# A change to a kernel

A Trainium2 kernel in raw Bass for eight cores. Each change is traced through the code before it is run; then its result is given, and at the end why.

## The inputs

The reference program's inputs, by name, type and shape, before any split over the cores:

~~~text
L0_attn_x: float32 [8, 2048, 1024]
L0_attn_Wq: float32 [1024, 1024]
L0_attn_Wk: float32 [1024, 1024]
L0_attn_Wv: float32 [1024, 1024]
L0_attn_Wo: float32 [1024, 1024]
L0_ffn_ln_gamma: float32 [1024]
L0_ffn_ln_beta: float32 [1024]
L0_ffn_fc1_q: int32 [1024, 4096]
L0_ffn_fc1_scales: float32 [8, 4096]
L0_ffn_fc1_bias: float32 [4096]
L0_ffn_fc2_q: int32 [4096, 1024]
L0_ffn_fc2_scales: float32 [32, 1024]
L0_ffn_fc2_bias: float32 [1024]
~~~

## The kernel

This version passes the check below. Parts that the changes do not touch are left out, as marked.

~~~python
import numpy as np
from contextlib import ExitStack
import concourse.bass as bass
import concourse.mybir as mybir
from concourse.bass_utils import run_bass_kernel_spmd
F32 = mybir.dt.float32
BF16 = mybir.dt.bfloat16
I32 = mybir.dt.int32
AF = mybir.ActivationFunctionType
ALU = mybir.AluOpType
P = 128
T = 2048
D = 1024
FF = 4096
TB = 512
NTB = 4
NP = 8
NU = 32
NFB = 16
# ... lines 20 to 37 left out
WO_O = 8192
RW_N = 19456
FW_O = [0, 8192]
# ... lines 41 to 54 stand in the diff
    if _p % 2 == 0:
        CHUNKS += [("v", _p // 2, 0), ("v", _p // 2, 1)]
CHUNKS += [("o", _j, 0) for _j in range(8)]
CI = {c: i for i, c in enumerate(CHUNKS)}
NCH = len(CHUNKS)
def cast_slots():
    out = {u: [] for u in range(NU)}
# ... lines 62 to 72 left out
def build_nc():
    nc = bass.Bass("TRN2", target_bir_lowering=False)
    def dram(nm, shape, dt=F32, kind="ExternalInput"):
        return nc.dram_tensor(nm, shape, dt, kind=kind).ap()
    x_in = dram("x_in", [T, D])
    xt = dram("xt", [D, T])
    wq = dram("wq", [NP, P, 1024])
    wk = dram("wk", [NP, P, 1024])
    wv = dram("wv", [4, P, 2048])
    wo = dram("wo", [8, P, 1024])
    fc1q = dram("fc1q", [NFB, P, 2048], I32)
    fc2q = dram("fc2q", [NFB, P, 2048], I32)
    s1 = dram("s1", [NFB, 2048])
    s2 = dram("s2", [NFB, 2048])
    b1 = dram("b1", [P, 32])
    b2 = dram("b2", [P, 8])
    lng = dram("lng", [P, 8])
    lnb = dram("lnb", [P, 8])
    identf = dram("identf", [P, P])
# ... lines 92 to 97 stand in the diff
    sbuf = lambda nm, shape, dt=F32: es.enter_context(nc.sbuf_tensor(nm, shape, dt))
    sem = lambda nm: es.enter_context(nc.semaphore(nm))
    with es:
        RX = sbuf("RX", [P, 16384])
        RH = sbuf("RH", [P, 16384])
        RW = sbuf("RW", [P, RW_N])
        ident = sbuf("ident", [P, P])
# ... lines 105 to 117 left out
        XB = RX[:].bitcast(BF16)
        HB = RH[:].bitcast(BF16)
        WB = RW[:].bitcast(BF16)
        WI = RW[:].bitcast(I32)
        def rh(o, n):
            return RH[:, o:o + n]
        def rw(o, n):
            return RW[:, o:o + n]
        def bank(b, o=0, n=512):
            return PS[:, 512 * b + o:512 * b + o + n]
        def hi_t(R, tb, kt, o=0, n=512):
            a = tb * 8192 + kt * 1024 + o
            return R[:, a:a + n]
        def lo_t(R, tb, kt, o=0, n=512):
            a = tb * 8192 + kt * 1024 + 512 + o
            return R[:, a:a + n]
        def tiles(R, tb, kt, n, lo):
            a = tb * 8192 + kt * 1024
            return R[:, a:a + n * 1024].rearrange("r (k w) -> r k w", k=n)[
                :, :, 512 * lo:512 * lo + 512]
        def split_at(ci):
            kind, i, c = CHUNKS[ci]
            if kind == "q":
                h = 2 * (WQ_O + 1024 * (i % 2))
            elif kind == "k":
                h = 2 * (WK_O + 1024 * (i % 2))
            elif kind == "o":
# ... lines 145 to 149 left out
        def fw_at(dc):
            fb, c = divmod(dc, 4)
            h = 2 * FW_O[fb % 2] + (c // 2) * 4096 + (c % 2) * 1024
            return h, h + 2048
        def ex(e, o=0, n=512):
# ... lines 155 to 167 stand in the diff
        bst = sem("bst")
        lst = sem("lst")
        lse = sem("lse")
        rst = sem("rst")
        st2 = sem("st2")
        hrw = sem("hrw")
# ... lines 174 to 186 stand in the diff
        vd = sem("vd")
        ad = sem("ad")
        ktd = sem("ktd")
# ... lines 190 to 206 left out
        orl = [sem("orl%d" % i) for i in range(NTB)]
# ... lines 208 to 211 left out
        dlo = sem("dlo")
        ymm = sem("ymm")
        yac = sem("yac")
# ... lines 215 to 225 stand in the diff
        fst = [sem("fst%d" % i) for i in range(NEX)]
        LDC = 16 * 6
        LASTN = 4 * (NFB - 1)
        block = es.enter_context(nc.Block())
        @block.sync
# ... lines 231 to 242 stand in the diff
                if dc >= 2:
                    sync.wait_ge(dlo, dc - 1)
                q, sc = (fc1q, s1) if c < 2 else (fc2q, s2)
                sync.dma_start(out=WI[:, DQ_O[s]:DQ_O[s] + 1024],
                               in_=q[fb][:, 1024 * (c % 2):1024 * (c % 2) + 1024]
                               ).then_inc(dql[s], 16)
# ... lines 249 to 266 stand in the diff
                    sync.wait_ge(wlo, ci - 1)
                src = {"q": wq, "k": wk, "v": wv, "o": wo}[kind]
                sync.dma_start(out=rw(SG_O + 1024 * (ci % 2), 1024),
                               in_=src[i][:, 1024 * c:1024 * c + 1024]
                               ).then_inc(wsl[ci % 2], 16)
            load_x_rows(0)
            sync.dma_start(out=ident[:], in_=identf).then_inc(ldc, 16)
            load_dq(0)
            load_dq(1)
            sync.dma_start(out=gs[:], in_=lng).then_inc(ldc, 16)
            sync.dma_start(out=bs[:], in_=lnb).then_inc(ldc, 16)
            sync.dma_start(out=b1s[:], in_=b1).then_inc(ldc, 16)
# ... lines 279 to 308 stand in the diff
                               ).then_inc(exl[e % NEX], 16)
                sync.dma_start(out=ex(e, 512), in_=z_sc[nt, tb]
                               ).then_inc(exl[e % NEX], 16)
            for u in range(NU):
                p, b = divmod(u, 4)
                if u == 0:
                    for ci in SPLIT[1]:
                        load_chunk(ci)
                if 1 <= u < NU - 1:
                    for ci in SPLIT[u + 1]:
                        load_chunk(ci)
                if u == 29:
# ... lines 321 to 330 stand in the diff
                    sync.dma_start(out=o_sc[p, b],
                                   in_=HB[:, 2 * OS_O + 1024 * (u % 2):
                                          2 * OS_O + 1024 * (u % 2) + 1024]
                                   ).then_inc(ost[u % 2], 16)
                if p == 7:
                    sync.wait_ge(kd, 28 + b + 1)
                    sync.wait_ge(ost[b % 2], 16 * ((24 + b) // 2 + 1))
                    sync.dma_start(
                        out=XB[:, b * 8192:b * 8192 + 7 * 1024]
# ... lines 340 to 345 stand in the diff
                sync.dma_start(out=outt[nt * P:nt * P + P, TB * tb:TB * tb + TB], in_=ex(e)
# ... lines 347 to 355 stand in the diff
                sync.wait_ge(fst[i], 16 * len(range(i, 32, NEX)))
        @block.gpsimd
        def _(gpsimd):
            def split_lo(ci):
                h, l = split_at(ci)
                gpsimd.wait_ge(whi, ci + 1)
                gpsimd.tensor_tensor(WB[:, l:l + 1024], rw(SG_O + 1024 * (ci % 2), 1024),
                                     WB[:, h:h + 1024], ALU.subtract).then_inc(wlo, 1)
# ... lines 364 to 394 stand in the diff
                for k in range(2):
                    gpsimd.dma_start(
                        out=st_sc[k].rearrange("(i r) -> r i", r=P),
# ... lines 398 to 430 stand in the diff
                vector.tensor_tensor(t, y, y, ALU.mult)
                vector.drain()
                vector.tensor_tensor(t, t, a, ALU.mult)
                vector.drain()
                vector.tensor_scalar(t, t, -0.5, 1.5, ALU.mult, ALU.add)
                vector.drain()
                vector.tensor_tensor(out, t, y, ALU.mult)
                vector.drain()
# ... lines 439 to 446 stand in the diff
                    vector.bn_aggr(MV[:, 2 * i:2 * i + 2], BN[:])
                    vector.drain()
                mv = MV[:, 8 * b:8 * b + 8].rearrange("r (i k) -> r i k", k=2)
                a = AV[:, 8 * b:8 * b + 8]
                vector.tensor_scalar_add(a[:, 0:4].unsqueeze(2), mv[:, :, 1:2], EPS_LN)
                vector.drain()
                vector.scalar_tensor_tensor(a[:, 4:8].unsqueeze(2), a[:, 0:4].unsqueeze(2),
                                            EPS_LN, mv[:, :, 1:2], ALU.mult, ALU.add)
                vector.tensor_copy(SR[:, 4 * b:4 * b + 4].unsqueeze(2), mv[:, :, 0:1])
                vector.drain()
                vector.engine_nop().then_inc(lst, 1)
                vector.wait_ge(lse, b + 1)
                newton(LT[:, 0:8], a, LT[:, 16:24], NW[:, 8 * b:8 * b + 8])
                vector.tensor_copy(SR[:, 16 + 4 * b:20 + 4 * b], NW[:, 8 * b:8 * b + 4])
                vector.drain()
# ... lines 462 to 478 stand in the diff
                vector.scalar_tensor_tensor(
                    rw(DQ_O[s], 1024), WI[:, DQ_O[s]:DQ_O[s] + 1024], -128.0,
                    rw(DQ_O[s] + 1024, 1024), ALU.add, ALU.mult).then_inc(dsc, 1)
            def y_lo(n):
                for ft in range(2):
# ... lines 484 to 486 left out
                    vector.tensor_tensor(WB[:, yb + 512:yb + 1024],
                                         rw(YT_O + 512 * (yi % 2), 512),
                                         WB[:, yb:yb + 512], ALU.subtract).then_inc(ylo, 1)
            def z_add(n, nt):
                zi = 8 * n + nt
                z = rh(4096 * (n % 4) + 512 * nt, 512)
                vector.wait_ge(zd, zi + 1)
                if n < 4:
                    vector.tensor_scalar(z, bank(zbank(zi)), 1.0, b2s[:, nt:nt + 1],
                                         ALU.mult, ALU.add).then_inc(zev, 1)
# ... lines 497 to 513 stand in the diff
                vector.tensor_scalar_min(rh(TQ_O, 512), bank(0), CLIP).then_inc(qmn, 1)
            def max_q(u):
                vector.wait_ge(qln, u + 1)
                if u >= 2:
                    vector.wait_ge(cd, 2 * (u - 2) + 2)
                vector.scalar_tensor_tensor(
                    rh(QB_O + 512 * (u % 2), 512), rh(TQ_O, 512), EPS_PHI, bank(0),
                    ALU.add, ALU.max).then_inc(qev, 1)
            def min_k(u):
                vector.wait_ge(kd, u + 1)
                vector.tensor_scalar_min(rh(TK_O, 512), bank(1), CLIP).then_inc(kmn, 1)
            def max_k(u):
# ... lines 526 to 528 left out
                vector.scalar_tensor_tensor(
                    rh(KB_O + 512 * (u % 2), 512), rh(TK_O, 512), EPS_PHI, bank(1),
                    ALU.add, ALU.max).then_inc(kev, 1)
            def masks(u):
                if u >= 1:
                    vector.wait_ge(cd, 2 * u)
                for i in range(2):
                    vector.wait_ge(ad, 2 * u + i + 1)
                    vector.tensor_tensor(rh(AM_O + 512 * i, 512), bank(3 + i), mask[:],
                                         ALU.mult).then_inc(aev, 1)
            def states(u):
                b = u % 4
                for c in range(4):
# ... lines 542 to 547 left out
                    for h in range(2):
# ... lines 549 to 553 left out
                        else:
                            vector.tensor_tensor(new, RH[r0:r1, st(j - 1):st(j - 1) + 65],
                                                 src, ALU.add)
                    vector.drain()
                vector.engine_nop().then_inc(sev, 1)
            def divide(u):
                if u >= 1:
                    vector.wait_ge(dd, u)
                for i in range(2):
                    vector.wait_ge(cd, 2 * u + i + 1)
                    g = bank(6 + i, 0, 260).rearrange("r (g e) -> r g e", e=65)
                    vector.tensor_scalar_add(DN[:, 4 * i:4 * i + 4].unsqueeze(2),
                                             g[:, :, 64:65], EPS_DEN)
                vector.drain()
                vector.reciprocal(DN[:, 8:16], DN[:, 0:8])
                vector.drain()
                for i in range(2):
                    g = bank(6 + i, 0, 260).rearrange("r (g e) -> r g e", e=65)
                    inst = vector.tensor_tensor(
                        rh(NM_O, 512).rearrange("r (g e) -> r g e", e=128)[
                            :, :, 64 * i:64 * i + 64],
                        g[:, :, 0:64],
                        DN[:, 8 + 4 * i:12 + 4 * i].unsqueeze(2).broadcast_to([P, 4, 64]),
                        ALU.mult)
                    if i == 1:
                        inst.then_inc(nev, 1)
            def o_parts(u):
                p, b = divmod(u, 4)
                if p == 7:
                    return hi_t(XB, b, 7), lo_t(XB, b, 7)
                o = 2 * OS_O + 1024 * (u % 2)
                return HB[:, o:o + 512], HB[:, o + 512:o + 1024]
            def o_lo(u):
# ... lines 587 to 614 stand in the diff
                if n == 0:
                    dequant(2)
# ... lines 617 to 644 stand in the diff
                vector.wait_ge(zsp[tb], 16)
            vector.memset(rh(V_O, 4160).rearrange("r (g e) -> r g e", e=65)[:, :, 64:65], 1.0)
            vector.drain()
# ... lines 648 to 651 left out
            for u in range(NU):
                nu = u + 1
                masks(u)
                if nu < NU:
                    min_q(nu)
                states(u)
                if nu < NU:
                    max_q(nu)
                divide(u)
                if nu < NU:
# ... lines 662 to 676 stand in the diff
                kind, i, c = CHUNKS[ci]
                h, _ = split_at(ci)
                if kind == "q" and i >= 2:
                    scalar.wait_ge(qd, 4 * (i - 1))
                if kind == "k" and i >= 2:
# ... lines 682 to 689 stand in the diff
                    scalar.wait_ge(dlo, 4 * NFB)
                scalar.wait_ge(wsl[ci % 2], 16 * (ci // 2 + 1))
                scalar.copy(WB[:, h:h + 1024], rw(SG_O + 1024 * (ci % 2), 1024)
                            ).then_inc(whi, 1)
            def root(b):
                scalar.wait_ge(lst, b + 1)
                scalar.activation(LT[:, 8:16], AV[:, 8 * b:8 * b + 8], AF.Ln)
                scalar.drain()
                scalar.activation(LT[:, 0:8], LT[:, 8:16], AF.Exp, scale=-0.5
                                  ).then_inc(lse, 1)
            def h_hi(b, kt):
                scalar.wait_ge(gbd, 8 * b + kt + 1)
                scalar.copy(hi_t(XB, b, kt), rh(HT_O + 512 * kt, 512)).then_inc(nhi, 1)
            def dq_hi(dc):
# ... lines 704 to 711 stand in the diff
                    scalar.wait_ge(zd, 32 * (fb - 1))
                scalar.copy(WB[:, h:h + 1024], rw(DQ_O[dc % 2], 1024)).then_inc(dhi, 1)
            def y_act(n):
                fb = n // 4
                for ft in range(2):
                    yi = 2 * n + ft
                    yb = 2 * (Y_O + 1024 * (n % 2) + 512 * ft)
                    scalar.wait_ge(ymm, yi + 1)
                    if yi >= 2:
                        scalar.wait_ge(ylo, yi - 1)
                    scalar.activation(rw(YT_O + 512 * (yi % 2), 512), bank(yi % 2),
                                      AF.Silu, bias=b1s[:, 2 * fb + ft:2 * fb + ft + 1])
                    if n >= 2 and ft == 0:
                        scalar.wait_ge(zd, 8 * (n - 1))
                    scalar.activation(WB[:, yb:yb + 512], bank(yi % 2),
# ... lines 727 to 737 stand in the diff
                                 in_=rh(4096 * tb, 4096).rearrange("r (n t) -> r n t", n=8)
                                 ).then_inc(zsp[tb], 16)
            def soft(done, tmp, at, u, landed):
                scalar.wait_ge(done, u + 1)
                scalar.activation(rh(at, 512), rh(at, 512), AF.Exp)
                scalar.drain()
                scalar.activation(rh(at, 512), rh(at, 512), AF.Ln, bias=1.0
                                  ).then_inc(landed, 1)
            def v_out(v, tt):
                g, b = divmod(v, 4)
                scalar.wait_ge(vd, 4 * v + tt + 1)
                if g >= 1:
                    scalar.wait_ge(cd, 2 * (8 * (g - 1) + 4 + b + 1))
                scalar.copy(rh(v_at(b, tt), 260).rearrange("r (h e) -> r h e", e=65)[:, :, 0:64],
                            bank(2, 0, 256).rearrange("r (h e) -> r h e", e=64)
                            ).then_inc(vev, 1)
            def k_rows(u):
# ... lines 755 to 757 left out
                scalar.copy(rh(KN_O, 512), bank(5)).then_inc(kne, 1)
            def o_hi(u):
                p, b = divmod(u, 4)
                scalar.wait_ge(dd, u + 1)
                if p == 7:
                    h = hi_t(XB, b, 7)
                else:
                    if u >= 2:
                        scalar.wait_ge(ost[u % 2], 16 * (u // 2))
                    o = 2 * OS_O + 1024 * (u % 2)
# ... lines 768 to 783 stand in the diff
                if n == 0:
                    dq_hi(2)
                y_act(n)
                if n < 3:
                    for kt in range(8):
                        h_hi(n + 1, kt)
                if n == 0:
                    dq_hi(3)
                if n == 2:
                    dq_hi(4)
                if n == 3:
                    for dc in (5, 6, 7):
# ... lines 796 to 810 stand in the diff
            for tb in range(2):
                scalar.wait_ge(zsp[tb], 16)
            for tt in range(4):
                v_out(0, tt)
            for u in range(NU):
                nu = u + 1
                nv = nu < NU and (nu // 4) % 2 == 0
# ... lines 818 to 823 left out
                if nu < NU:
# ... lines 825 to 827 left out
                for ci in SPLIT[u]:
                    split_hi(ci)
                if nv:
                    v_out(v, 3)
                if nu < NU:
                    soft(kmn, 0, TK_O, nu, kln)
                if u == NU - 1:
# ... lines 835 to 840 left out
        def _(tensor):
# ... lines 842 to 844 left out
                return tensor.matmul(out, ll, rh_, start=False, stop=stop)
            def proj_q(u, half):
# ... lines 847 to 853 stand in the diff
                        tensor.wait_ge(yac, 8 * NFB)
                w = 2 * (WQ_O + 1024 * (p % 2))
                for kt in range(4 * half, 4 * half + 4):
                    inst = mm3(bank(0), WB[:, w + 128 * kt:w + 128 * kt + 128],
                               WB[:, w + 1024 + 128 * kt:w + 1024 + 128 * kt + 128],
                               hi_t(XB, b, kt), lo_t(XB, b, kt),
                               start=(kt == 0), stop=(kt == 7))
                if half == 1:
                    inst.then_inc(qd, 1)
            def proj_k(u, half):
# ... lines 864 to 870 stand in the diff
                for kt in range(4 * half, 4 * half + 4):
                    inst = mm3(bank(1), WB[:, w + 128 * kt:w + 128 * kt + 128],
                               WB[:, w + 1024 + 128 * kt:w + 1024 + 128 * kt + 128],
                               hi_t(XB, b, kt), lo_t(XB, b, kt),
                               start=(kt == 0), stop=(kt == 7))
                if half == 1:
                    inst.then_inc(kd, 1)
# ... lines 878 to 884 stand in the diff
                for kt in range(8):
                    inst = mm3(bank(2, 0, 256), hi_t(XB, b, kt, 128 * tt, 128),
                               lo_t(XB, b, kt, 128 * tt, 128),
                               WB[:, w + 256 * kt:w + 256 * kt + 256],
                               WB[:, w + 2048 + 256 * kt:w + 2048 + 256 * kt + 256],
                               start=(kt == 0), stop=(kt == 7))
                inst.then_inc(vd, 1)
            def scores(u):
# ... lines 893 to 898 left out
                for c in range(4):
                    for h in range(2):
                        r0, r1 = 64 * h, 64 * h + 64
                        inst = tensor.matmul(
                            bank(3 + h, 128 * c, 128), RH[r0:r1, k + 128 * c:k + 128 * c + 128],
# ... lines 904 to 908 left out
                for c in range(4):
                    inst = tensor.transpose(bank(5, 128 * c, 128), rh(k + 128 * c, 128), ident[:])
                inst.then_inc(ktd, 1)
            def state_steps(u):
                p, b = divmod(u, 4)
# ... lines 914 to 918 left out
                for c in range(4):
                    if not (b == 3 and c == 3):
                        inst = tensor.matmul(
                            bank(6 + c // 2, 130 * (c % 2), 130), rh(KN_O + 128 * c, 128),
                            rh(v_at(b, c) + 130 * (p % 2), 130), start=True, stop=True)
# ... lines 924 to 927 left out
            def outputs(u):
                p, b = divmod(u, 4)
# ... lines 930 to 932 left out
                for c in range(4):
                    first = b == 0 and c == 0
                    for h in range(2):
                        inst = tensor.matmul(
                            bank(6 + h, 65 * c, 65), rh(AM_O + 512 * h + 128 * c, 128),
                            rh(v_at(b, c) + 130 * (p % 2) + 65 * h, 65),
                            start=True, stop=first)
                    for h in range(2):
                        r0, r1 = 64 * h, 64 * h + 64
                        if not first:
                            inst = tensor.matmul(
                                bank(6 + h, 65 * c, 65),
# ... lines 945 to 949 left out
            def turn(u):
                tensor.wait_ge(nev, u + 1)
                for c in range(4):
                    inst = tensor.transpose(bank(5, 128 * c, 128), rh(NM_O + 128 * c, 128),
                                            ident[:])
                inst.then_inc(dd, 1)
            def wo_mm(i, half):
                tb, jt = divmod(i, 8)
                if half == 0:
                    tensor.wait_ge(wlo, CI["o", jt, 0] + 1)
                    tensor.wait_ge(orl[tb], 16)
                    tensor.wait_ge(olo, 28 + tb + 1)
                    if i < 2:
                        tensor.wait_ge([qev, kev][i], NU)
                    else:
                        tensor.wait_ge(gmu, i - 1)
                w = 2 * (WO_O + 1024 * jt)
                for kt in range(4 * half, 4 * half + 4):
                    inst = mm3(bank(i % 2), WB[:, w + 128 * kt:w + 128 * kt + 128],
                               WB[:, w + 1024 + 128 * kt:w + 1024 + 128 * kt + 128],
                               hi_t(XB, tb, kt), lo_t(XB, tb, kt),
# ... lines 971 to 973 left out
            def turn_x(b):
                tensor.wait_ge(hrw, 4 * b + 4)
                for kt in range(8):
                    if 8 * b + kt >= 2:
                        tensor.wait_ge(gbd, 8 * b + kt - 1)
# ... lines 979 to 985 stand in the diff
                w = 2 * FW_O[fb % 2]
                for ft in range(2):
                    yi = 2 * n + ft
                    if yi >= 2:
                        tensor.wait_ge(yac, yi - 1)
                    if tb == 0:
# ... lines 992 to 998 stand in the diff
                                   hi_t(XB, tb, kt), lo_t(XB, tb, kt),
                                   start=(kt == 0), stop=(kt == 7))
                    inst.then_inc(ymm, 1)
            def z_mm(m):
                fb, tb = divmod(m, 4)
                w = 2 * FW_O[fb % 2] + 4096
                for nt in range(8):
                    zi = 8 * m + nt
                    if nt == 0:
                        tensor.wait_ge(dlo, 4 * fb + 4)
# ... lines 1009 to 1015 left out
                    for ft in range(2):
                        a = w + 1024 * ft + 128 * nt
                        yb = 2 * (Y_O + 1024 * (m % 2) + 512 * ft)
                        inst = mm3(bank(zbank(zi)), WB[:, a:a + 128],
                                   WB[:, a + 2048:a + 2048 + 128],
                                   WB[:, yb:yb + 512], WB[:, yb + 512:yb + 1024],
                                   start=(ft == 0), stop=(ft == 1))
                    inst.then_inc(zd, 1)
            tensor.wait_ge(ldc, LDC)
            turn_x(0)
            for n in range(4 * NFB + 1):
                if n < 4 * NFB:
# ... lines 1028 to 1038 left out
            tensor.wait_ge(zev, 32 * NFB)
            for tt in range(4):
                proj_v(0, tt)
            for u in range(NU):
                nu = u + 1
                nv = nu < NU and (nu // 4) % 2 == 0
                v = 4 * (nu // 8) + nu % 4
                if nu < NU:
# ... lines 1047 to 1054 left out
                if nu < NU:
# ... lines 1056 to 1059 left out
                if nu < NU:
# ... lines 1061 to 1068 left out
                if nu < NU:
# ... lines 1070 to 1082 left out
def kernel(L0_attn_x, L0_attn_Wq, L0_attn_Wk, L0_attn_Wv, L0_attn_Wo,
# ... lines 1084 to 1091 left out
    common = {
        "wq": by_rows(L0_attn_Wq, P), "wk": by_rows(L0_attn_Wk, P),
        "wv": by_rows(L0_attn_Wv, 256), "wo": by_rows(L0_attn_Wo, P),
        "fc1q": np.ascontiguousarray(
            i32(L0_ffn_fc1_q).reshape(8, P, NFB, 256).transpose(2, 1, 0, 3).reshape(NFB, P, 2048)),
        "fc2q": np.ascontiguousarray(
            i32(L0_ffn_fc2_q).reshape(NFB, 2, P, D).transpose(0, 2, 1, 3).reshape(NFB, P, 2048)),
        "s1": np.ascontiguousarray(
            f32(L0_ffn_fc1_scales).reshape(8, NFB, 256).transpose(1, 0, 2).reshape(NFB, 2048)),
        "s2": f32(L0_ffn_fc2_scales).reshape(NFB, 2048),
# ... lines 1102 to 1111 left out
    in_maps = [dict(common, x_in=x[b], xt=np.ascontiguousarray(x[b].T))
# ... lines 1113 to 1115 left out
~~~

## The check

Each version is built for the chip and then run in the instruction-level simulator with its race detector on. The run must end, and the outputs must be finite and agree with the reference within bounds. A version can fail by a data race, a semaphore race, a deadlock, NaN or inf, wrong values, a read of memory that it has not written, or a refusal by the build. The simulator fills memory that was never written with NaN and refuses most reads of bytes that still belong to an earlier tile. The race detector takes semaphore waits and drains, with what follows from them, as order. Queue order serves between TensorE's matmuls and transposes, except in the row-tile case below; on another engine it does not order a compute instruction's write after an earlier compute instruction's read, whatever the distance. It also counts as data races, when nothing orders them, two engines on one PSUM bank and 32-partition quadrant, reads included; two matmuls from different row tiles of one tiling mode into one bank and quadrant; and two Pool instructions in which different Q7 cores both read or both write the same 16 partitions, the cores being counted from each operand's start partition. A wait on an engine's compute instruction covers its earlier compute instructions. Most reads of SBUF or PSUM bytes last written under another tensor's name are refused, padding included.

## Change 1, to the kernel above

~~~diff
--- before.py
+++ after.py
@@ -41,14 +41,14 @@
 Y_O = 12288
 YT_O = 14336
 DQ_O = [16384, 4096]
-RT_O = [[6144, 7168, 15360, 18432], [8192, 9216, 10240, 11264]]
+RT_O = [6144, 7168, 15360, 18432]
 HT_O = 12288
-XC_O = [16384, 17408, 15360]
-NXC = 3
-MR_O = [18432, 3072]
-MW_O = [16384, 17408]
-G_O = 6144
-NEX = 6
+XC_O = 6144
+XD_O = 7168
+XR_O = 15360
+XN0 = 8
+XSTEP = 3
+NEX = 10
 CHUNKS = [("q", 0, 0), ("k", 0, 0), ("v", 0, 0), ("v", 0, 1)]
 for _p in range(1, NP):
     CHUNKS += [("q", _p, 0), ("k", _p, 0)]
@@ -92,6 +92,7 @@
     maskw = dram("maskw", [P, 512], BF16)
     outt = dram("outt", [D, T], kind="ExternalOutput")
     st_sc = dram("st_sc", [2, T], kind="Internal")
+    xn_sc = dram("xn_sc", [NTB, 4, P, 2048], BF16, kind="Internal")
     o_sc = dram("o_sc", [NP, NTB, P, 1024], BF16, kind="Internal")
     z_sc = dram("z_sc", [8, NTB, P, TB], kind="Internal")
     es = ExitStack()
@@ -155,13 +156,17 @@
             i = e % NEX
             if i < 4:
                 return rh(12288 + 1024 * i + o, n)
-            return rw(4096 + 1024 * (i - 4) + o, n)
+            return rw([4096, 5120, 6144, 7168, 0, 2048][i - 4] + o, n)
+        def rt(b, tt):
+            if b == 1:
+                return rw(RT_O[tt], 1024)
+            return rh([0, None, 4096, 8192][b] + 1024 * tt, 1024)
         def st(j):
             return ST_O + 65 * (j % 8)
         def v_at(b, tt):
             return V_O + (4 * b + tt) * 260
         ldc = sem("ldc")
-        xnl = [sem("xnl%d" % i) for i in range(8)]
+        xnl = [sem("xnl%d" % i) for i in range(16)]
         wsl = [sem("wsl%d" % i) for i in range(2)]
         whi = sem("whi")
         wlo = sem("wlo")
@@ -174,13 +179,15 @@
         thd = sem("thd")
         gbd = sem("gbd")
         nhi = sem("nhi")
-        nfr = sem("nfr")
-        mrl = [sem("mrl%d" % i) for i in range(2)]
-        xcl = [sem("xcl%d" % i) for i in range(NXC)]
+        nfr = [sem("nfr%d" % i) for i in range(2)]
+        xcl = sem("xcl")
+        xrl = sem("xrl")
         rsb = sem("rsb")
         rmu = sem("rmu")
         rhi = sem("rhi")
         rlo = sem("rlo")
+        xst = sem("xst")
+        xrd = [sem("xrd%d" % i) for i in range(NTB)]
         zsp = [sem("zsp%d" % i) for i in range(NTB)]
         qd = sem("qd")
         kd = sem("kd")
@@ -215,11 +222,7 @@
         ylo = sem("ylo")
         zd = sem("zd")
         zev = sem("zev")
-        mwl = [sem("mwl%d" % i) for i in range(2)]
         exl = [sem("exl%d" % i) for i in range(NEX)]
-        esb = sem("esb")
-        emu = sem("emu")
-        epr = sem("epr")
         gsi = sem("gsi")
         gmu = sem("gmu")
         oev = sem("oev")
@@ -231,12 +234,9 @@
         def _(sync):
             def load_x_rows(b):
                 for tt in range(4):
-                    if b >= 2:
-                        sync.wait_ge(thd, [8, 24][b - 2])
                     r = 4 * b + tt
-                    sync.dma_start(out=rw(RT_O[b == 1][tt], 1024),
-                                   in_=x_in[r * P:(r + 1) * P, :]
-                                   ).then_inc(xnl[4 * (b == 1) + tt], 16)
+                    sync.dma_start(out=rt(b, tt), in_=x_in[r * P:(r + 1) * P, :]
+                                   ).then_inc(xnl[r], 16)
             def load_dq(dc):
                 fb, c = divmod(dc, 4)
                 s = dc % 2
@@ -249,18 +249,28 @@
                 sync.dma_start(out=rw(DQ_O[s] + 1024, 1024),
                                in_=sc[fb:fb + 1, 1024 * (c % 2):1024 * (c % 2) + 1024]
                                .partition_broadcast(P)).then_inc(dql[s], 16)
-            def load_stats(at, landed, tb):
-                for k in range(2):
-                    sync.dma_start(
-                        out=rw(at[tb % 2] + 512 * k, 512),
-                        in_=st_sc[k:k + 1, TB * tb:TB * tb + TB].partition_broadcast(P)
-                    ).then_inc(landed[tb % 2], 16)
             def load_xc(m):
                 tb, q4 = divmod(m, 4)
+                if m == 0:
+                    sync.wait_ge(st2, 32)
+                    sync.wait_ge(thd, 32)
+                else:
+                    sync.wait_ge(rlo, m)
+                if q4 == 0:
+                    for k in range(2):
+                        sync.dma_start(
+                            out=rw([XR_O, 18432][k], 512),
+                            in_=st_sc[k:k + 1, TB * tb:TB * tb + TB].partition_broadcast(P)
+                        ).then_inc(xrl, 16)
                 sync.dma_start(
-                    out=rw(XC_O[m % NXC], 1024).rearrange("r (k t) -> r k t", k=2),
+                    out=rw(XC_O, 1024).rearrange("r (k t) -> r k t", k=2),
                     in_=xt[256 * q4:256 * q4 + 256, TB * tb:TB * tb + TB]
-                    .rearrange("(k r) t -> r k t", r=P)).then_inc(xcl[m % NXC], 16)
+                    .rearrange("(k r) t -> r k t", r=P)).then_inc(xcl, 16)
+            def keep_xc(m):
+                tb, q4 = divmod(m, 4)
+                sync.wait_ge(rlo, m + 1)
+                sync.dma_start(out=xn_sc[tb, q4], in_=WB[:, 2 * XD_O:2 * XD_O + 2048]
+                               ).then_inc(xst, 16)
             def load_chunk(ci):
                 kind, i, c = CHUNKS[ci]
                 if ci >= 2:
@@ -279,30 +289,27 @@
             sync.dma_start(out=b2s[:], in_=b2).then_inc(ldc, 16)
             sync.dma_start(out=mask[:], in_=maskw).then_inc(ldc, 16)
             load_x_rows(1)
-            load_dq(2)
-            load_dq(3)
             load_x_rows(2)
             load_x_rows(3)
-            for dc in range(4, 4 * NFB):
+            for dc in range(2, 4 * NFB):
                 load_dq(dc)
-            sync.wait_ge(dlo, 4 * NFB)
-            sync.wait_ge(st2, 32)
-            sync.wait_ge(thd, 32)
-            load_stats(MR_O, mrl, 0)
-            for m in range(NXC):
-                load_xc(m)
+                m, r = divmod(dc - 6 - XN0 + 3, XSTEP)
+                if r == 0 and 0 <= m <= 16:
+                    if m >= 1:
+                        keep_xc(m - 1)
+                    if m < 16:
+                        load_xc(m)
+            sync.wait_ge(rlo, 16)
             load_chunk(0)
             load_chunk(1)
-            sync.wait_ge(zd, 8 * LASTN)
-            load_stats(MR_O, mrl, 1)
-            for m in range(NXC, 16):
-                if m in (6, 10):
-                    sync.wait_ge(rmu, 4 * (m - 6) // 4 + 4)
-                    load_stats(MR_O, mrl, (m - 6) // 4 + 2)
-                sync.wait_ge(rlo, m - NXC + 1)
-                load_xc(m)
-                if m in (8, 9):
-                    load_chunk(m - 6)
+            sync.wait_ge(xst, 16 * 16)
+            for tb in range(NTB):
+                sync.wait_ge(ymm, 2 * (LASTN + tb + 1))
+                sync.dma_start(
+                    out=XB[:, 8192 * tb:8192 * tb + 8192].rearrange("r (q w) -> r q w", q=4),
+                    in_=xn_sc[tb].rearrange("q r w -> r q w")).then_inc(xrd[tb], 16)
+                if tb in (1, 2):
+                    load_chunk(tb + 1)
             def load_ex(e):
                 tb, nt = divmod(e, 8)
                 sync.dma_start(out=ex(e), in_=xt[nt * P:nt * P + P, TB * tb:TB * tb + TB]
@@ -321,10 +328,7 @@
                     for tb in range(NTB):
                         sync.wait_ge(zsp[tb], 16)
                     sync.wait_ge(vd, 64)
-                    sync.wait_ge(rlo, 16)
-                    load_stats(MW_O, mwl, 0)
-                    load_stats(MW_O, mwl, 1)
-                    for e in range(NEX):
+                    for e in range(6):
                         load_ex(e)
                 if u < 28:
                     sync.wait_ge(olo, u + 1)
@@ -340,6 +344,10 @@
                         .rearrange("r (p w) -> r p w", p=7),
                         in_=o_sc[0:7, b].rearrange("p r w -> r p w")
                     ).then_inc(orl[b], 16)
+            sync.wait_ge(kd, NU)
+            sync.wait_ge(wlo, NCH)
+            for e in range(6, NEX):
+                load_ex(e)
             for e in range(32):
                 tb, nt = divmod(e, 8)
                 sync.wait_ge(oev, e + 1)
@@ -347,9 +355,6 @@
                                ).then_inc(fst[e % NEX], 16)
                 f = e + NEX - 2
                 if e >= 2 and f < 32:
-                    if f % 8 == 0 and f >= 16:
-                        sync.wait_ge(emu, f - 8)
-                        load_stats(MW_O, mwl, f // 8)
                     sync.wait_ge(fst[f % NEX], 16 * (f // NEX))
                     load_ex(f)
             for i in range(NEX):
@@ -364,31 +369,29 @@
             def h_lo(b, kt):
                 gpsimd.wait_ge(nhi, 8 * b + kt + 1)
                 gpsimd.tensor_tensor(lo_t(XB, b, kt), rh(HT_O + 512 * kt, 512),
-                                     hi_t(XB, b, kt), ALU.subtract).then_inc(nfr, 1)
+                                     hi_t(XB, b, kt), ALU.subtract).then_inc(nfr[0], 1)
             def dq_lo(dc):
                 h, l = fw_at(dc)
                 gpsimd.wait_ge(dhi, dc + 1)
                 gpsimd.tensor_tensor(WB[:, l:l + 1024], rw(DQ_O[dc % 2], 1024),
                                      WB[:, h:h + 1024], ALU.subtract).then_inc(dlo, 1)
             def x_sub(m):
-                tb = m // 4
-                gpsimd.wait_ge(xcl[m % NXC], 16 * (m // NXC + 1))
-                gpsimd.wait_ge(mrl[tb % 2], 32 * (tb // 2 + 1))
-                t = rw(XC_O[m % NXC], 1024).rearrange("r (k t) -> r k t", k=2)
-                a = rw(MR_O[tb % 2], 512).unsqueeze(1).broadcast_to([P, 2, TB])
+                gpsimd.wait_ge(xcl, 16 * (m + 1))
+                gpsimd.wait_ge(xrl, 32 * (m // 4 + 1))
+                t = rw(XC_O, 1024).rearrange("r (k t) -> r k t", k=2)
+                a = rw(XR_O, 512).unsqueeze(1).broadcast_to([P, 2, TB])
                 gpsimd.tensor_tensor(t, t, a, ALU.subtract).then_inc(rsb, 1)
-            for kt in range(4):
+            dq_lo(0)
+            for kt in range(0, 8, 2):
                 h_lo(0, kt)
-            dq_lo(0)
-            for kt in range(4, 8):
-                h_lo(0, kt)
-            dq_lo(1)
+                if kt == 2:
+                    dq_lo(1)
             dq_lo(2)
-            for kt in range(8):
+            for kt in range(0, 8, 2):
                 h_lo(1, kt)
             dq_lo(3)
             for b in range(2, 4):
-                for kt in range(8):
+                for kt in range(0, 8, 2):
                     h_lo(b, kt)
             gpsimd.wait_ge(rst, 4)
             with nc.allow_non_contiguous_dma(reason="token statistics to rows"):
@@ -398,33 +401,19 @@
                         in_=SR[:, 16 * k:16 * k + 16]).then_inc(st2, 16)
             for dc in range(4, 4 * NFB):
                 dq_lo(dc)
-            for tb in range(NTB):
-                for q4 in range(4):
-                    x_sub(4 * tb + q4)
-                if tb in (1, 2):
-                    split_lo(2 * tb - 2)
-                    split_lo(2 * tb - 1)
+                m, r = divmod(dc - 4 - XN0, XSTEP)
+                if r == 0 and 0 <= m < 16:
+                    x_sub(m)
+            for ci in range(4):
+                split_lo(ci)
             for u in range(NU):
                 for ci in SPLIT[u]:
                     split_lo(ci)
-            def e_sub(e):
-                tb = e // 8
-                gpsimd.wait_ge(exl[e % NEX], 32 * (e // NEX + 1))
-                gpsimd.wait_ge(mwl[tb % 2], 32 * (tb // 2 + 1))
-                if e >= 4:
-                    gpsimd.wait_ge(gmu, e - 3)
-                gpsimd.tensor_tensor(rw(G_O + 512 * (e % 4), 512), ex(e),
-                                     rw(MW_O[tb % 2], 512), ALU.subtract).then_inc(esb, 1)
             def e_add(e):
                 gpsimd.wait_ge(gmu, e + 1)
                 gpsimd.tensor_tensor(ex(e), ex(e), ex(e, 512), ALU.add).then_inc(oev, 1)
-            gpsimd.wait_ge(wlo, NCH)
-            for e in range(4):
-                e_sub(e)
             for e in range(32):
                 e_add(e)
-                if e + 4 < 32:
-                    e_sub(e + 4)
         @block.vector
         def _(vector):
             def newton(y, a, t, out):
@@ -439,8 +428,8 @@
             def row_stats(b):
                 for tt in range(4):
                     i = 4 * b + tt
-                    vector.wait_ge(xnl[4 * (b == 1) + tt], 16 * max(1, b))
-                    xn = rw(RT_O[b == 1][tt], 1024)
+                    vector.wait_ge(xnl[i], 16)
+                    xn = rt(b, tt)
                     vector.bn_stats(BN[:, 0:6], xn[:, 0:512])
                     vector.bn_stats(BN[:, 6:12], xn[:, 512:1024])
                     vector.drain()
@@ -462,17 +451,27 @@
                 vector.engine_nop().then_inc(rst, 1)
                 for tt in range(4):
                     i = 4 * b + tt
-                    xn = rw(RT_O[b == 1][tt], 1024)
+                    xn = rt(b, tt)
                     vector.tensor_scalar(xn, xn, MV[:, 2 * i:2 * i + 1],
                                          NW[:, 8 * b + 4 + tt:8 * b + 5 + tt],
                                          ALU.subtract, ALU.mult).then_inc(hrw, 1)
             def h_out(b, kt):
                 vector.wait_ge(thd, 8 * b + kt + 1)
                 if b >= 1:
-                    vector.wait_ge(nfr, 8 * (b - 1) + kt + 1)
+                    vector.wait_ge(nfr[kt % 2], 4 * (b - 1) + kt // 2 + 1)
                 vector.tensor_scalar(rh(HT_O + 512 * kt, 512), bank(6 + kt % 2),
                                      gs[:, kt:kt + 1], bs[:, kt:kt + 1], ALU.mult, ALU.add
                                      ).then_inc(gbd, 1)
+            def h_lo(b, kt):
+                vector.wait_ge(nhi, 8 * b + kt + 1)
+                vector.tensor_tensor(lo_t(XB, b, kt), rh(HT_O + 512 * kt, 512),
+                                     hi_t(XB, b, kt), ALU.subtract).then_inc(nfr[1], 1)
+            def h_all(b):
+                for kt in range(8):
+                    h_out(b, kt)
+                    if kt >= 2 and kt % 2 == 0:
+                        h_lo(b, kt - 1)
+                h_lo(b, 7)
             def dequant(dc):
                 s = dc % 2
                 vector.wait_ge(dql[s], 32 * (dc // 2 + 1))
@@ -497,17 +496,22 @@
                 else:
                     vector.tensor_tensor(z, bank(zbank(zi)), z, ALU.add).then_inc(zev, 1)
             def x_mul(m):
-                tb = m // 4
+                tb, q4 = divmod(m, 4)
                 vector.wait_ge(rsb, m + 1)
-                t = rw(XC_O[m % NXC], 1024).rearrange("r (k t) -> r k t", k=2)
-                a = rw(MR_O[tb % 2] + 512, 512).unsqueeze(1).broadcast_to([P, 2, TB])
+                t = rw(XC_O, 1024).rearrange("r (k t) -> r k t", k=2)
+                a = rw(18432, 512).unsqueeze(1).broadcast_to([P, 2, TB])
                 vector.tensor_tensor(t, t, a, ALU.mult).then_inc(rmu, 1)
+                vector.drain()
+                z = rh(4096 * tb + 1024 * q4, 1024)
+                vector.scalar_tensor_tensor(z, rw(XC_O, 1024), 2.0, z, ALU.mult, ALU.add)
+                vector.drain()
             def x_lo(m):
-                tb, q4 = divmod(m, 4)
                 vector.wait_ge(rhi, m + 1)
-                t = rw(XC_O[m % NXC], 1024).rearrange("r (k t) -> r k t", k=2)
-                vector.tensor_tensor(tiles(XB, tb, 2 * q4, 2, 1), t,
-                                     tiles(XB, tb, 2 * q4, 2, 0), ALU.subtract
+                if m >= 1:
+                    vector.wait_ge(xst, 16 * m)
+                d = WB[:, 2 * XD_O:2 * XD_O + 2048].rearrange("r (k w) -> r k w", k=2)
+                t = rw(XC_O, 1024).rearrange("r (k t) -> r k t", k=2)
+                vector.tensor_tensor(d[:, :, 512:1024], t, d[:, :, 0:512], ALU.subtract
                                      ).then_inc(rlo, 1)
             def min_q(u):
                 vector.wait_ge(qd, u + 1)
@@ -587,28 +591,16 @@
                 h, l = o_parts(u)
                 vector.wait_ge(ohi, u + 1)
                 vector.tensor_tensor(l, bank(5), h, ALU.subtract).then_inc(olo, 1)
-            def e_pre(e):
-                tb = e // 8
-                g = rw(G_O + 512 * (e % 4), 512)
-                vector.wait_ge(esb, e + 1)
-                vector.tensor_tensor(g, g, rw(MW_O[tb % 2] + 512, 512), ALU.mult
-                                     ).then_inc(emu, 1)
-                vector.drain()
-                vector.scalar_tensor_tensor(g, ex(e, 512), 0.5, g, ALU.mult, ALU.add
-                                            ).then_inc(epr, 1)
             def e_mul(e):
                 vector.wait_ge(gsi, e + 1)
                 vector.wait_ge(wod, e + 1)
-                vector.tensor_tensor(ex(e, 512), bank(e % 2), rw(G_O + 512 * (e % 4), 512),
-                                     ALU.mult).then_inc(gmu, 1)
+                vector.tensor_tensor(ex(e, 512), bank(e % 2), ex(e, 512), ALU.mult
+                                     ).then_inc(gmu, 1)
             row_stats(0)
+            dequant(0)
+            dequant(1)
             vector.wait_ge(ldc, LDC)
-            for kt in range(4):
-                h_out(0, kt)
-            dequant(0)
-            for kt in range(4, 8):
-                h_out(0, kt)
-            dequant(1)
+            h_all(0)
             for n in range(4 * NFB + 1):
                 if n < 3:
                     row_stats(n + 1)
@@ -617,28 +609,26 @@
                 if n < 4 * NFB:
                     y_lo(n)
                 if n == 0:
-                    for kt in range(8):
-                        h_out(1, kt)
+                    h_all(1)
                     dequant(3)
                 if n == 3:
                     dequant(5)
                 if 4 <= n and n + 4 < 4 * NFB:
                     dequant(n + 4)
-                tb = n - LASTN
-                last = 0 <= tb < NTB
+                m, r = divmod(n - XN0, XSTEP)
+                xc = r == 0 and 0 <= m < 16
                 for j in range(4):
-                    if last:
-                        x_mul(4 * tb + j)
                     if n >= 1:
                         z_add(n - 1, 2 * j)
                         z_add(n - 1, 2 * j + 1)
-                    if last:
-                        x_lo(4 * tb + j)
+                    if xc and j == 1:
+                        x_mul(m)
+                    if xc and j == 3:
+                        x_lo(m)
                     if n == 3 and j in (1, 3):
                         dequant(6 + j // 2)
                 if n in (1, 2):
-                    for kt in range(8):
-                        h_out(n + 1, kt)
+                    h_all(n + 1)
                 if n == 2:
                     dequant(4)
             for tb in range(3):
@@ -662,15 +652,10 @@
                     min_k(nu)
                     max_k(nu)
                 if u == NU - 1:
-                    e_pre(0)
-                    e_pre(1)
                     e_mul(0)
                 o_lo(u)
-            e_pre(2)
             for e in range(1, 32):
                 e_mul(e)
-                if e + 2 < 32:
-                    e_pre(e + 2)
         @block.scalar
         def _(scalar):
             def split_hi(ci):
@@ -682,8 +667,6 @@
                     scalar.wait_ge(kd, 4 * (i - 1))
                 if kind == "v" and i >= 1:
                     scalar.wait_ge(vd, 16 * i)
-                if kind == "o" and i == 0:
-                    scalar.wait_ge(rlo, 16)
                 if ci == 0:
                     scalar.wait_ge(zd, 8 * LASTN)
                 if ci == 2:
@@ -704,8 +687,6 @@
                 fb, c = divmod(dc, 4)
                 h, _ = fw_at(dc)
                 scalar.wait_ge(dsc, dc + 1)
-                if fb == 1 and c == 0:
-                    scalar.wait_ge(thd, 16)
                 if fb >= 2 and c < 2:
                     scalar.wait_ge(ymm, 8 * (fb - 1))
                 if fb >= 2 and c >= 2:
@@ -727,11 +708,12 @@
                                       AF.Silu, bias=b1s[:, 2 * fb + ft:2 * fb + ft + 1]
                                       ).then_inc(yac, 1)
             def x_hi(m):
-                tb, q4 = divmod(m, 4)
                 scalar.wait_ge(rmu, m + 1)
-                scalar.copy(tiles(XB, tb, 2 * q4, 2, 0),
-                            rw(XC_O[m % NXC], 1024).rearrange("r (k t) -> r k t", k=2)
-                            ).then_inc(rhi, 1)
+                if m >= 1:
+                    scalar.wait_ge(xst, 16 * m)
+                d = WB[:, 2 * XD_O:2 * XD_O + 2048].rearrange("r (k w) -> r k w", k=2)
+                scalar.copy(d[:, :, 0:512],
+                            rw(XC_O, 1024).rearrange("r (k t) -> r k t", k=2)).then_inc(rhi, 1)
             def z_spill(tb):
                 scalar.wait_ge(zev, 8 * (LASTN + tb + 1))
                 scalar.dma_start(out=z_sc[:, tb].rearrange("n r t -> r n t"),
@@ -768,16 +750,13 @@
                     h = HB[:, o:o + 512]
                 scalar.copy(h, bank(5)).then_inc(ohi, 1)
             def e_silu(e):
-                scalar.wait_ge(epr, e + 1)
-                g = rw(G_O + 512 * (e % 4), 512)
-                scalar.activation(g, g, AF.Silu).then_inc(gsi, 1)
+                scalar.wait_ge(exl[e % NEX], 32 * (e // NEX + 1))
+                scalar.activation(ex(e, 512), ex(e, 512), AF.Silu, scale=0.5).then_inc(gsi, 1)
             root(0)
-            for kt in range(4):
+            dq_hi(0)
+            dq_hi(1)
+            for kt in range(8):
                 h_hi(0, kt)
-            dq_hi(0)
-            for kt in range(4, 8):
-                h_hi(0, kt)
-            dq_hi(1)
             for n in range(4 * NFB):
                 if n < 3:
                     root(n + 1)
@@ -796,15 +775,15 @@
                         dq_hi(dc)
                 if 4 <= n and n + 4 < 4 * NFB:
                     dq_hi(n + 4)
+                m, r = divmod(n - XN0, XSTEP)
+                if r == 0 and 0 <= m < 16:
+                    x_hi(m)
                 tb = n - LASTN
-                if tb >= 0:
-                    for q4 in range(4):
-                        x_hi(4 * tb + q4)
-                    if tb in (1, 2):
-                        split_hi(2 * tb - 2)
-                        split_hi(2 * tb - 1)
-                    if tb >= 1:
-                        z_spill(tb - 1)
+                if tb in (1, 2):
+                    split_hi(2 * tb - 2)
+                    split_hi(2 * tb - 1)
+                if tb >= 1:
+                    z_spill(tb - 1)
             z_spill(3)
             soft(qmn, 0, TQ_O, 0, qln)
             soft(kmn, 0, TK_O, 0, kln)
@@ -847,7 +826,7 @@
                 p, b = divmod(u, 4)
                 if half == 0:
                     tensor.wait_ge(wlo, CI["q", p, 0] + 1)
-                    tensor.wait_ge(rlo, 4 * b + 4)
+                    tensor.wait_ge(xrd[b], 16)
                     if u >= 1:
                         tensor.wait_ge(qev, u)
                     else:
@@ -864,7 +843,7 @@
                 p, b = divmod(u, 4)
                 if half == 0:
                     tensor.wait_ge(wlo, CI["k", p, 0] + 1)
-                    tensor.wait_ge(rlo, 4 * b + 4)
+                    tensor.wait_ge(xrd[b], 16)
                     if u >= 1:
                         tensor.wait_ge(kev, u)
                 w = 2 * (WK_O + 1024 * (p % 2))
@@ -878,7 +857,7 @@
             def proj_v(v, tt):
                 g, b = divmod(v, 4)
                 tensor.wait_ge(wlo, CI["v", g, 1] + 1)
-                tensor.wait_ge(rlo, 4 * b + 4)
+                tensor.wait_ge(xrd[b], 16)
                 if 4 * v + tt >= 1:
                     tensor.wait_ge(vev, 4 * v + tt)
                 w = 2 * WV_O
@@ -979,7 +958,7 @@
                     for tt in range(4):
                         inst = tensor.transpose(
                             bank(6 + kt % 2, 128 * tt, 128),
-                            rw(RT_O[b == 1][tt] + 128 * kt, 128), ident[:])
+                            rt(b, tt)[:, 128 * kt:128 * kt + 128], ident[:])
                     inst.then_inc(thd, 1)
             def y_mm(n):
                 fb, tb = divmod(n, 4)
@@ -992,7 +971,7 @@
                         tensor.wait_ge(dlo, 4 * fb + 2)
                     for kt in range(8):
                         if fb == 0:
-                            tensor.wait_ge(nfr, 8 * tb + kt + 1)
+                            tensor.wait_ge(nfr[kt % 2], 4 * tb + kt // 2 + 1)
                         a = w + 256 * kt + 128 * ft
                         inst = mm3(bank(yi % 2), WB[:, a:a + 128],
                                    WB[:, a + 2048:a + 2048 + 128],
~~~

### Trace

1. Hunks, in order.
- Constants: RT_O becomes four RW rows for b=1. XC_O becomes 6144 and NEX 10; XD_O 7168 and XR_O 15360 are new, with XN0=8 and XSTEP=3. MR_O, MW_O and G_O go.
- DRAM: xn_sc is added.
- ex() gets six RW slots; rt(b, tt) puts b=0, 2, 3 into RH.
- Semaphores: xnl 16, nfr a pair, single xcl, xrl, xst, xrd[4]; mrl, mwl, esb, emu, epr go.
- sync: load_x_rows without waits, new load_xc/keep_xc, dc loop from 2, reload of XB from xn_sc, late load_ex(6..9).
- gpsimd: even h_lo only, x_sub inside the dq loop, e_sub gone.
- vector: odd h_lo, x_mul also adds 2*xn to z, x_lo writes XD, e_pre gone.
- scalar: x_hi writes XD, e_silu uses scale=0.5, the `thd, 16` and `rlo, 16` waits go.
- tensor: proj_q/k/v wait on xrd[b], turn_x reads rt, y_mm waits on nfr[kt%2].

2. Row buffers. Do rows loaded without waits land on live bytes? rt(0) is RH 0..4096, rt(2) 4096..8192, rt(3) 8192..12288; HT starts at 12288. rt(1) is RW 6144, 7168, 15360, 18432. FW takes 0..4096 and 8192..12288, Y and YT 12288..15360, DQ 16384..18432 and 4096..6144. Nothing overlaps at load time, which also accounts for the removed `thd, 16` wait: FW slot 1 no longer shares with rt(1).
z_add(1) writes RH 4096..8192, which is rt(2). h_all(2) at n=1 waits thd up to 24 before z_add(1) runs at n=2. z_add(2) on rt(3) follows h_all(3), thd 32. z_add(0) waits zd 1, and the matmuls under it need h of block 0, so the rt(0) transposes are done. z_add(3) reuses HT; z_mm(3) consumes y_mm(3), which waited nfr[0] and nfr[1] to 16, so every HT reader has finished.

3. Split h_lo. Pool takes kt 0, 2, 4, 6, Vector 1, 3, 5, 7. y_mm waits `nfr[kt % 2], 4 * tb + kt // 2 + 1`: tb=0, kt=7 asks nfr[1]>=4, tb=3, kt=6 asks nfr[0]>=16. Each semaphore has one engine incrementing it in order.
Can Vector stall on itself? h_all runs h_out 0, 1, 2, then h_lo 1; h_lo(0,1) needs nhi 2, which scalar gives after gbd 2. The last trip, h_lo(7), needs nhi 8 after gbd 8. No cycle. At the head, vector runs dequant 0, 1, scalar dq_hi 0, 1, Pool dq_lo(0), h_lo 0, 2, dq_lo(1): consistent.

4. The xn pipeline trips. sync: `divmod(dc - 6 - XN0 + 3, XSTEP)` gives m=0 at dc=11, m=1 at 14, m=15 at 56, m=16 at 59. Pool's x_sub(0) follows dq_lo(12), x_sub(15) follows dq_lo(57). Vector and scalar handle m at n=8+3m: 8, 11, ..., 53.
Deadlock? load_xc(m) waits rlo m, from n=5+3m on Vector. That iteration needs dq chunks up to 9+3m; sync has already issued through 11+3m. No cycle.
First load_xc waits st2 32 and thd 32, so rt(1) bytes under XC, XD and XR are free and st_sc is written. XR for tb=1 is reloaded at m=4 after rlo 4, past x_sub(3) and x_mul(3). xcl: load m follows rlo m, whose chain includes the wait for 16*m, so one semaphore suffices.

5. x_mul arithmetic. XC holds k*512+t for feature tiles 2*q4+k; z at `4096 * tb + 1024 * q4` has the same layout. z gains 2*xn, and Silu with scale=0.5 gives silu(xn + 0.5*z), the same argument as the removed e_pre. Drains stand before and after the in-place scalar_tensor_tensor, so neighbouring z_add writes on the same block are ordered, as is the XC product. z_spill waits zev of n>=60, after x_mul(15) at n=53 in Vector order with a drain.

6. XD reuse inside the loop. x_hi(m) and x_lo(m) both wait `xst, 16 * m` for m>=1, so the store of m-1 has finished reading XD. keep_xc(m) waits rlo m+1, after rhi. For m=15 they wait xst 240. The last store, keep_xc(15), raises xst to 256. Who waits 256? Only sync's `sync.wait_ge(xst, 16 * 16)`, further down.

7. What reuses XD at 7168..8192 next? sync runs `sync.wait_ge(rlo, 16)`, load_chunk(0), load_chunk(1), and only then the xst wait. load_chunk(ci) writes `rw(SG_O + 1024 * (ci % 2), 1024)` and waits only for ci >= 2. SG_O's own line is left out, so the printed lines must place it.
In the passing version load_chunk(0) is issued while FW slot 0, FW slot 1, Y, YT, XC (15360, 16384, 17408) and MR (18432) can be live. That leaves 4096..8192 for the 2048 words of SG.
The scalar wait `dlo, 4 * NFB`, beside the first "v" chunk, protects DQ slot 1 at 4096, which fits WV at 4096..6144. ex slots there are loaded after vd 64 without a wlo wait. G_O=6144, by contrast, was entered only after `wlo, NCH`, and the new ex slots at 6144 and 7168 also follow `wlo, NCH`. So SG is 6144..8192: chunk 0 lands on XC, chunk 1 on XD.

8. Chunk 0 on XC: rlo 16 follows x_lo(15), x_hi(15) and the drained add, so XC is free. Chunk 1 on XD: keep_xc(15) reads 7168..8192 and was issued at dc=59. Between come load_dq(60..63), waiting dlo 59 to 62, and rlo 16. None of these follows from keep_xc(15)'s completion: dlo comes from Pool, whose chain reaches no wait on xst above 240, and rlo 16 precedes the store itself.
Does the common sync queue order them? The Trainium skill's DMA page says completion is not FIFO per issuing engine and that placement on one queue is no substitute for the completion semaphore. A DMA write to XD and an earlier DMA read of XD are therefore unordered. Not closed.

9. Reload of XB. After xst 256, each tb waits `ymm, 2 * (LASTN + tb + 1)`: 122 for tb=0, 128 for tb=3, past the last y_mm on that block. Layout "(q w)" with w=2048 matches XD's two kt tiles of hi 512 and lo 512. proj waits xrd[b] 16. XR at 15360 versus the last "o" chunk: scalar passed x_hi(15), which implies rmu 16 and x_sub(15). These close.

10. Tail. ex slots 6..9 wait kd 32 and wlo NCH. e_silu(e) waits exl 32*(e//10+1); the sync loop loads f=e+8 from e=2 (f=10, fst[0]>=16) to e=23 (f=31). e_mul waits gsi and wod, e_add waits gmu. No cycle appears in the printed lines.

11. Weighing. Arithmetic, layouts and progress hold. The remaining fault is on XD: the last xn store reads it while load_chunk(1) may overwrite it, since the xst 256 wait stands after the load. In time the two are several iterations apart, so values would likely be right, but a detector that accepts only semaphore order should report it. It rests on SG_O=6144, inferred from printed uses. Forecast: a data race between the two sync DMAs on RW 7168..8192.

Verdict before the run: it fails with a data race (chance of passing: 23 in 100).

### Result

The version passed the check. It also gave the right result on a Trainium2 chip.

## Why change 1 passed

A near version failed with a data race:

~~~text
RaceCondition: Single-core race (core 0)
READ(RH) without proper synchronization with prior op WRITE(RH) which is DVE instruction #245, but this READ is only synchronized with DVE instructions through #244.
Prior Instruction I-1471 : DVE TensorScalarPtr out=[dt.float32@RH_set:[[16384, 128], [1, 1024]]] in=[dt.float32@RW_set+6144:[[19456, 128], [1, 1024]], 2, dt.float32@RH_set:[[16384, 128], [1, 1024]]] op0=AluOpType.mult reverse0=False op1=AluOpType.add reverse1=False apply_transpose=False is_tensor_scalar_addr=False is_scalar_tensor_tensor=True is_tensor_tensor_scan=False negate_second_output=False 
[cut]
~~~

From that version to this one:

~~~diff
--- before.py
+++ after.py
@@ -185,5 +185,4 @@
         rsb = sem("rsb")
         rmu = sem("rmu")
-        rzi = sem("rzi")
         rhi = sem("rhi")
         rlo = sem("rlo")
@@ -506,4 +505,5 @@
                 z = rh(4096 * tb + 1024 * q4, 1024)
                 vector.scalar_tensor_tensor(z, rw(XC_O, 1024), 2.0, z, ALU.mult, ALU.add)
+                vector.drain()
             def x_lo(m):
                 vector.wait_ge(rhi, m + 1)
~~~

The easiest place to break is the new in-place add in `x_mul`: `vector.scalar_tensor_tensor(z, rw(XC_O, 1024), 2.0, z, ALU.mult, ALU.add)`. The next `z_add` on that block reads and rewrites z on the same engine. The closing `vector.drain()` orders it.

The near version differs in program order only by lacking that drain; the removed `rzi` line is just a declaration. Its message names the write: RH offset 0, 1024 elements, from RW+6144, times 2. That is m=0, run at n=8. The reader is not named. It is likely `z_add(8, 0)` at n=9, since `rh(4096 * (n % 4) + 512 * nt, 512)` returns to offset 0 there. The rule comes from the check and the message: Vector queue order does not serve, only waits and drains.

The other tight place is XD. The last store, `keep_xc(15)`, is followed by `load_dq(60)` and `load_dq(61)`. Before `load_dq(63)`, sync waits `dlo` 62, which needs `dql` of chunk 61. The DMA page says that when a later descriptor of one queue and engine completes, an earlier one has finished reading. All these transfers span 128 partitions, so k is 16. `load_chunk(1)` therefore follows the read, wherever `SG_O` lies. That the detector reasons this way is likely, not shown.

The trace in hindsight. Step 8 went wrong in "A DMA write to XD and an earlier DMA read of XD are therefore unordered", and step 11 built its forecast on that. It is true that the `dlo` chain reaches no wait on `xst` above 240, but the step looked only for `xst` and did not follow `dlo` back to its DMA. `dq_lo(61)` needs `dhi`, `dsc` and `dql[1]` of `load_dq(61)`, which sync issued after the store at dc=59. `sync.wait_ge(dlo, dc - 1)` at dc=63 thus waits for a later transfer on the same queue.

The step also took the page's warning that completion is not FIFO, which concerns writes and engines that the later transfer does not use, as covering an earlier read on the same engines. The same page says earlier reads have finished when a later descriptor of the same queue and engine completes.

Step 7 placed SG at 6144 by inference; the chain makes that placement immaterial. Step 5 did visit the line that the near version lacks and closed it correctly, but it was not ranked as the riskiest access.

To carry over. When a buffer is reused after a DMA has read it, trace the issuing engine's later waits back to any full completion of a later DMA on the same queue and the same engines, and check whether the reuse is itself a DMA write whose packets follow the read's in the same rings, before calling the reuse unordered. When a Vector instruction updates in place what later Vector instructions read, look for a drain or wait after it.
